# A change to a kernel

A Trainium2 kernel in raw Bass. Each change is traced through the code before it is run; then its result is given, and at the end why.

## The inputs

The reference program's inputs, by name, type and shape:

~~~text
x: float32 [64, 128, 512]
cond_1024: float32 [64, 512]
L0_cond_Wz: float32 [1024, 512]
L0_cond_bz: float32 [512]
L0_cond_Wr: float32 [1024, 512]
L0_cond_br: float32 [512]
L0_cond_Wh: float32 [1024, 512]
L0_cond_bh: float32 [512]
L0_cond_Wp: float32 [512, 512]
L0_cond_bp: float32 [512]
~~~

## The kernel

This version passes the check below. Parts that the changes do not touch are left out, as marked.

~~~python
from contextlib import ExitStack
import concourse.bass as bass
from concourse import mybir
ALU = mybir.AluOpType
ACT = mybir.ActivationFunctionType
F32 = mybir.dt.float32
F32R = mybir.dt.float32r
F16 = mybir.dt.float16
BF16 = mybir.dt.bfloat16
U32 = mybir.dt.uint32
AX_X = mybir.AxisListType.X
P = 128
CHUNK = 4
BLOCK = 8
RING = 4
R, Z, C, PROP = range(4)
GATES = 3
EXP_MASK = 0x7F800000
TOP = 14
TOP_IN = 12
FLOOR = 2.0**-47
WARM = 4
PIECES = (slice(0, 4), slice(4, 6), slice(6, 8))
PROP_SHARE = 1.75
AHEAD = 4
MAG_AT = {1: (0, 1), 3: (2, 3)}
SCALE_AT = 4
SPLIT_AT = {5: (0, 1), 6: (2, 3)}
SEVEN = range(2, 15)
A11, A12, A21, A22, S1, S2, S3, S4 = range(8)
B11, T1, T2, B21, B22, T3, T4 = range(7)
FACTORS = {1: (A11, B11), 2: (S1, T1), 3: (S2, T2), 4: (A12, B21), 5: (S4, B22), 6: (S3, T3), 7: (A22, T4)}
ORDER = [(0, 1), (0, 2), (0, 3), (0, 4), (0, 5), (0, 6), (1, 1), (0, 7), (1, 2), (1, 3), (1, 4), (1, 5), (1, 6),
         (2, 1), (2, 2), (1, 7), (2, 3), (2, 5), (2, 4), (2, 6), (2, 7)]
STAGES_AT = [((), (0, 1)), ((), (2, 3, 4)), ((), (5, 6)), ((7, 8), (9,)), ((), (10, 11, 12)), ((), (13, 14)), ((), (15, 16, 17)), ((18, 19), (20,))]
SLOT_AT = {2: (5, 6, 7, 8, 9, 10, 11), 3: (4, 5, 6, 7, 7, 8, 9)}
SLOT_AT_LATER = (1, 2, 3, 4, 5, 6, 7)
SUM_AT = {2: (5, 6, 9, 10), 3: (3, 5, 6, 6)}
SUM_AT_LATER = (0, 1, 5, 3)
SEVEN_SCALE_AT = {2: 4}
SEVEN_SCALE_AT_LATER = 0
SEVEN_MAG_AT = {2: (1, 1, 3, 3), 3: (-4, -3, -2, -1)}
SEVEN_MAG_AT_LATER = (-5, -5, -1, -1)
WSUM_AT = (2, 4, 5, 6, 7, 8, 9, 10, 11, 12, 13, 14)
def gru_kernel(nc, x, h0, wz, wr, wh, wp, biases, out):
    BLOCKS, _, KC, _, B = x.shape
    H = wp.shape[0]
    D = wr.shape[0] - H
    assert D == H == KC * P
    T = BLOCKS * BLOCK
    N = BLOCK * B
    GROUPS = GATES * KC
    PER_GROUP = 3 * KC
    PER_BLOCK = GROUPS * PER_GROUP
    BANKS = 4
    LAST = BLOCKS - 1
    HALF = BLOCK // 2
    TAIL_SHARES = [PROP_SHARE if step % CHUNK == CHUNK - 1 else 1 for step in range(BLOCK + PIECES[-1].start)]
    PLAIN = SEVEN.start * GROUPS
    BANK_A, BANK_B, BANK_C = {R: 0, Z: 3, C: 0}, 1, 2
    def group_of(n):
        if n < PLAIN:
            m, n = divmod(n, GROUPS)
            steps = slice(0, BLOCK)
        else:
            piece, n = divmod(n - PLAIN, GROUPS)
            m, steps = LAST, PIECES[piece]
        g, j = divmod(n, KC)
        return m, g, j, steps
    def piece_at(s):
        return [s in range(BLOCK)[steps] for steps in PIECES].index(True)
    def in_tail(steps):
        share, count = sum(TAIL_SHARES[:steps]) / sum(TAIL_SHARES), 0
        for piece in PIECES:
            part = (piece.stop - piece.start) / BLOCK
            count += min(int(max(share, 0) / part * PER_BLOCK + 0.001), PER_BLOCK)
            share -= part
        return count
    def groups_for(g, t):
        m, s = divmod(t, BLOCK)
        front = PLAIN + GROUPS * piece_at(s) if m == LAST else GROUPS * m
        return front + KC * (g + 1)
    def starts(t):
        m, s = divmod(t, BLOCK)
        return m <= LAST and m not in SEVEN and (s == 0 or m == LAST and s == PIECES[piece_at(s)].start)
    def issued(t):
        m, s = divmod(t, BLOCK)
        if m >= LAST - 1:
            return PER_BLOCK * SEVEN.start + in_tail(t + 1 - BLOCK * (LAST - 1))
        if m >= SEVEN.start - 1:
            return PER_BLOCK * SEVEN.start
        first = PER_BLOCK + AHEAD * PER_GROUP if m == 0 else PER_BLOCK * (m + 1)
        return first + (PER_BLOCK * (m + 2) - first) * (s + 1) // BLOCK
    def fill_of(t):
        first = issued(t - 1) if t else PER_BLOCK + AHEAD * PER_GROUP
        return first, (first + issued(t)) // 2, issued(t)
    def stages_of(t):
        m, s = divmod(t, BLOCK)
        return STAGES_AT[s] if m + 1 in SEVEN else ((), ())
    def sevens(m, g):
        return GATES * (m - SEVEN.start) + g + 1
    def x_splits(m):
        return sum(T4 + 1 if n in SEVEN else KC for n in range(m % 2, m + 1, 2))
    def slots_at(t):
        return [(m, slot) for m in SEVEN for slot, s in enumerate(SLOT_AT.get(m, SLOT_AT_LATER)) if BLOCK * (m - 2) + s == t]
    def sums_at(t):
        return [(m, slot) for m in SEVEN for slot, s in zip((T1, T2, T3, T4), SUM_AT.get(m, SUM_AT_LATER)) if BLOCK * (m - 2) + s == t]
    def mags_at(t):
        plain = [(LAST, k) for s, ks in MAG_AT.items() for k in ks if BLOCK * (LAST - 2) + s == t]
        return plain + [(m, k) for m in SEVEN for k, s in enumerate(SEVEN_MAG_AT.get(m, SEVEN_MAG_AT_LATER)) if BLOCK * (m - 2) + s == t]
    def scale_at(m):
        return SEVEN_SCALE_AT.get(m, SEVEN_SCALE_AT_LATER) if m in SEVEN else SCALE_AT
    def wsum_of(t):
        return divmod(WSUM_AT.index(t), 4) if t in WSUM_AT else (None, None)
    rows = "(k p) n -> p k n"
    w_in = {R: wr[0:D, :].rearrange(rows, p=P), Z: wz[0:D, :].rearrange(rows, p=P), C: wh[0:D, :].rearrange(rows, p=P)}
    w_rec = {R: wr[D:, :].rearrange(rows, p=P), Z: wz[D:, :].rearrange(rows, p=P),
             C: wh[D:, :].rearrange(rows, p=P), PROP: wp.rearrange(rows, p=P)}
    with ExitStack() as ctx:
        def sb(name, shape, dt=F32):
            return ctx.enter_context(nc.sbuf_tensor(name, shape, dt))
        def sem(name):
            return ctx.enter_context(nc.semaphore(name))
# ... lines 124 to 126 left out
        wrec_lo = [sb(f"wrec_lo{g}", [P, KC, H], F16) for g in range(4)]
        bias = sb("bias", [P, 4, KC])
        prop_bias = sb("prop_bias", [P, KC, B])
        x_blk = [sb(f"x_blk{n}", [P, KC, BLOCK, B]) for n in range(RING)]
        x_hi = [sb(f"x_hi{n}", [P, T4 + 1, N], F16) for n in range(2)]
        x_lo = [sb(f"x_lo{n}", [P, T4 + 1, N], F16) for n in range(2)]
        sum_a, sum_b, sum_c = (sb(f"sum_{n}", [P, 2, N // 2]) for n in "abc")
        x_part = [sb(f"x_part{n}", [P, GATES, KC, BLOCK, B]) for n in range(2)]
        def stage_in(g, k):
            if g == R:
                sums = (win_hi, win_lo)[k // 2][R][:, S1:S4 + 1].rearrange("p q k n -> p (q k n)").bitcast(F32)
                return sums[:, k % 2 * H:(k % 2 + 1) * H]
            return x_part[0][:, g].rearrange("p j s b -> p (j s b)")[:, k * H:(k + 1) * H]
        stage_rec = [x_part[1][:, g].rearrange("p j s b -> p (j s b)").rearrange("p (k n) -> p k n", k=KC) for g in range(GATES)]
        stage_rec.append(x_blk[RING - 1][:].rearrange("p k s b -> p (k s b)").rearrange("p (k n) -> p k n", k=KC))
        def win_rows(split, g, k):
            return split[g][:, k // 2:4:2, k % 2, :]
        def in_halves(ap):
            return ap.rearrange("p (n c) -> p n c", n=2)
        def win_quarter(g, jh, kh):
            return w_in[g][:, 2 * kh:2 * kh + 2, jh * (H // 2):(jh + 1) * (H // 2)]
        def x_quarter(m, kh, nh):
            return x_blk[m % RING][:, 2 * kh:2 * kh + 2, nh * HALF:(nh + 1) * HALF, :].rearrange("p k s b -> p k (s b)")
        def part_quarter(m, g, jh, nh):
            return x_part[m % 2][:, g, 2 * jh:2 * jh + 2, nh * HALF:(nh + 1) * HALF, :].rearrange("p j s b -> p j (s b)")
        early_sums = [in_halves(split[1][:, T3:T4 + 1].rearrange("p t n -> p (t n)").bitcast(F32)) for split in (x_hi, x_lo)]
        def x_sum(m, slot):
            early = m == SEVEN[0] or m == SEVEN[1] and slot in (T1, T2)
            return (early_sums if early else (sum_a[:], sum_b[:]))[slot in (T2, T4)]
        def x_factor(m, slot):
            quarter = {B11: (0, 0), B21: (1, 0), B22: (1, 1)}
            return x_quarter(m, *quarter[slot]) if slot in quarter else x_sum(m, slot)
        WSUMS = [(S1, sum_b), (S3, sum_a), (S2, sum_b), (S4, sum_c)]
        SCALED = (Z, C, R)
        HALVES = [slice(0, KC // 2), slice(KC // 2, KC)]
        WHOLE = [slice(0, KC)]
        h_even_odd = [sb("h_even", [P, KC, B]), sb("h_odd", [P, KC, B])]
        h_prop = sb("h_prop", [P, KC, B])
        h_split = sb("h_split", [P, KC, 2, B], F16)
        q_split = sb("q_split", [P, KC, 2, B], F16)
        p_split = q_split
        gate = [sb(f"gate{g}", [P, KC, B]) for g in range(4)]
        q_full = sb("q_full", [P, KC, B])
        keep = sb("keep", [P, KC, B])
        new = sb("new", [P, KC, B])
        ones = sb("ones", [P, P], BF16)
        floor = h_even_odd[0][:].rearrange("p k b -> p (k b)").bitcast(BF16)
        HS, WIN, XM = 4, 5, 5 + GATES
        mag = sb("mag", [P, XM], BF16)
        mag_win = sb("mag_win", [P, KC], BF16)
        mag_r = sb("mag_r", [P, 2], BF16)
        mag_x = [sb(f"mag_x{n}", [P, KC], BF16) for n in range(2)]
        pow2 = sb("pow2", [P, XM])
        inv_pow2 = sb("inv_pow2", [P, XM])
        scale = sb("scale", [P, XM])
        unscale = sb("unscale", [P, XM])
        seed_scale = sb("seed_scale", [P, 4])
        x_pow2 = sb("x_pow2", [P, 2])
        x_inv_pow2 = sb("x_inv_pow2", [P, 2])
        x_scale = sb("x_scale", [P, 2])
        part_unscale = sb("part_unscale", [P, 2, GATES])
        warm = sb("warm", [P, 1])
        h_scale, h_unscale = scale[:, HS:HS + 1], unscale[:, HS:HS + 1]
        acc_bank = [ctx.enter_context(nc.psum_tensor(f"acc{g}", [P, 2, KC, B], F32)) for g in range(4)]
        acc = [bank[:, 0] for bank in acc_bank]
        def mag_sum(col):
            bank = col if col < HS else col - WIN if WIN <= col < XM else PROP
            return acc_bank[bank][:, 1, 0, col:col + 1]
        x_acc = [ctx.enter_context(nc.psum_tensor(f"x_acc{n}", [P, N], F32)) for n in range(BANKS)]
        h0_loaded, bias_loaded = sem("h0_loaded"), sem("bias_loaded")
        win_loaded = [[sem(f"win_loaded{g}_{k}") for k in range(KC)] for g in range(GATES)]
        wrec_loaded = [sem(f"wrec_loaded{g}") for g in range(4)]
        x_first_loaded = [sem(f"x_first_loaded{k}") for k in range(KC)]
        x_loaded, stored = [sem(f"x_loaded{n}") for n in range(RING)], [sem(f"stored{n}") for n in range(RING)]
        floor_ready, acc_opened, warm_ready = sem("floor_ready"), sem("acc_opened"), sem("warm_ready")
        mag_ready = [sem(f"mag_ready{g}") for g in range(XM)]
        mag_reduced = [sem(f"mag_reduced{g}") for g in range(XM)]
        mag_x_ready, mag_x_reduced = sem("mag_x_ready"), sem("mag_x_reduced")
        pow2_ready, scale_ready, unscale_ready = ([sem(f"{what}_ready{g}") for g in range(XM)] for what in ("pow2", "scale", "unscale"))
        x_pow2_ready, x_scale_ready, part_unscale_ready = sem("x_pow2_ready"), sem("x_scale_ready"), sem("part_unscale_ready")
        seed_scale_ready = [sem(f"seed_scale_ready{g}") for g in range(4)]
        win_hi_ready, win_lo_ready = ([sem(f"win_{part}_ready{g}") for g in range(GATES)] for part in ("hi", "lo"))
        wrec_hi_ready, wrec_lo_ready = ([sem(f"wrec_{part}_ready{g}") for g in range(4)] for part in ("hi", "lo"))
        ones_ready, prop_bias_ready = sem("ones_ready"), sem("prop_bias_ready")
        x_hi_ready, x_lo_ready = ([sem(f"x_{part}_ready{n}") for n in range(2)] for part in ("hi", "lo"))
        x_group_summed, x_group_out = sem("x_group_summed"), sem("x_group_out")
        quarters_loaded = [sem(f"quarters_loaded{n}") for n in "abc"]
        wsum_made = sem("wsum_made")
        x_sum_made = {slot: sem(f"x_sum_made{slot}") for slot in (T1, T2, T3, T4)}
        wsum_hi_ready, wsum_lo_ready = sem("wsum_hi_ready"), sem("wsum_lo_ready")
        seven_summed = sem("seven_summed")
        first_copied, c22_begun, c12_begun, c11_out = sem("first_copied"), sem("c22_begun"), sem("c12_begun"), sem("c11_out")
        c12_out, c22_out, c21_out = sem("c12_out"), sem("c22_out"), sem("c21_out")
        seed_ready = [sem(f"seed_ready{g}") for g in range(4)]
        product_done = [sem(f"product_done{g}") for g in range(4)]
        gate_ready = [sem(f"gate_ready{g}") for g in range(4)]
        PARTS = {R: 2, Z: 1, C: 2, PROP: 2}
        q_hi_ready, q_full_ready, q_lo_ready = sem("q_hi_ready"), sem("q_full_ready"), sem("q_lo_ready")
        keep_ready, new_ready = sem("keep_ready"), sem("new_ready")
        h_new_ready, h_prop_ready = sem("h_new_ready"), sem("h_prop_ready")
        h_hi_ready, h_lo_ready = sem("h_hi_ready"), sem("h_lo_ready")
        p_hi_ready, p_lo_ready = sem("p_hi_ready"), sem("p_lo_ready")
        out_ready = sem("out_ready")
        def propagates(t):
            return t % CHUNK == CHUNK - 1 and t < T - 1
        def props_before(t):
            return t // CHUNK
        def x_loads(m):
            return 32 * (m // RING) + (16 if m % RING else 0)
        block = ctx.enter_context(nc.Block())
        @block.sync
        def _(sp):
            def load_x(m):
                sp.dma_start(x_blk[m % RING][:], x[m]).then_inc(x_loaded[m % RING], 16)
            def load_rec(g):
                sp.dma_start(stage_rec[g], w_rec[g]).then_inc(wrec_loaded[g], 16)
            for k in range(KC):
                sp.dma_start(x_blk[0][:, k], x[0, :, k]).then_inc(x_first_loaded[k], 16)
                sp.dma_start(stage_in(R, k), w_in[R][:, k, :]).then_inc(win_loaded[R][k], 16)
            sp.dma_start(bias[:], biases).then_inc(bias_loaded, 16)
            for g in (Z, C):
                for k in range(KC):
                    sp.dma_start(stage_in(g, k), w_in[g][:, k, :]).then_inc(win_loaded[g][k], 16)
            sp.dma_start(h_prop[:], h0).then_inc(h0_loaded, 16)
            load_x(1)
            for g in range(4):
                load_rec(g)
            load_x(2)
            def load_sums_first(g):
                if g:
                    sp.wait_ge(wsum_made, 4 * g)
                sp.dma_start(sum_a[:], win_quarter(g, 1, 0)).then_inc(quarters_loaded[0], 16)
                sp.dma_start(sum_b[:], win_quarter(g, 1, 1)).then_inc(quarters_loaded[1], 16)
            def load_sums_next(g):
                if g:
                    sp.wait_ge(wsum_lo_ready, 4 * g)
                sp.dma_start(sum_c[:], win_quarter(g, 0, 0)).then_inc(quarters_loaded[2], 16)
            def load_sums_last(g):
                sp.wait_ge(wsum_made, 4 * g + 3)
                sp.dma_start(sum_c[:], win_quarter(g, 0, 1)).then_inc(quarters_loaded[2], 16)
            load_sums_first(R)
            load_sums_next(R)
            sp.wait_ge(wrec_hi_ready[PROP], 2)
            sp.wait_ge(wrec_lo_ready[PROP], 2)
            load_x(3)
            def store(m, steps):
                sp.wait_ge(out_ready, BLOCK * m + steps.stop)
                sp.dma_start(out[m][:, :, steps, :], x_blk[m % RING][:, :, steps, :]).then_inc(stored[m % RING], 16)
            def load_half(m, steps):
                sp.wait_ge(stored[m % RING], 32 * (m // RING - 1) + 16 * (steps.stop // HALF))
                sp.dma_start(x_blk[m % RING][:, :, steps, :], x[m][:, :, steps, :]).then_inc(x_loaded[m % RING], 16)
            FIRST, SECOND = slice(0, HALF), slice(HALF, BLOCK)
            for m in range(LAST):
# ... lines 280 to 291 left out
                if m == 0:
                    load_sums_last(Z)
                    load_sums_first(C)
                    load_sums_next(C)
            store(LAST, slice(0, BLOCK - 1))
            store(LAST, slice(BLOCK - 1, BLOCK))
            for n in range(RING):
                sp.wait_ge(stored[n], 32 * len(range(n, BLOCKS, RING)))
        @block.scalar
        def _(act):
            def split_x(m, k):
                act.wait_ge(x_scale_ready, m + 1)
                nc.scalar.activation(x_hi[m % 2][:, k, :], x_blk[m % RING][:, k].rearrange("p s b -> p (s b)"), ACT.Copy,
                                     scale=x_scale[:, m % 2:m % 2 + 1]).then_inc(x_hi_ready[m % 2], 1)
            def copy_group(n):
                m, g, j, steps = group_of(n)
                act.wait_ge(x_group_summed, n + 1)
                unscaled = m == 0 and g == R
                if m == 0 and not unscaled:
                    act.wait_ge(part_unscale_ready, SCALED.index(g) + 1)
                elif m and j == 0:
                    act.wait_ge(part_unscale_ready, GATES + m)
                    if m == 1:
                        act.wait_ge(wrec_lo_ready[g], 1)
                cols = (steps.stop - steps.start) * B
                nc.scalar.activation(x_part[m % 2][:, g, j, steps].rearrange("p s b -> p (s b)"), x_acc[n % BANKS][:, 0:cols],
                                     ACT.Identity, bias=bias[:, g, j:j + 1],
                                     scale=1.0 if unscaled else part_unscale[:, m % 2, g:g + 1]).then_inc(x_group_out, 1)
            def split_in(g, k):
                act.wait_ge(scale_ready[WIN + g], 1)
                nc.scalar.activation(win_rows(win_hi, g, k), in_halves(stage_in(g, k)), ACT.Copy,
                                     scale=scale[:, WIN + g:WIN + g + 1]).then_inc(win_hi_ready[g], 1)
            def split_slot(m, slot):
                act.wait_ge(x_scale_ready, m + 1)
                if slot in x_sum_made:
                    act.wait_ge(x_sum_made[slot], m - SEVEN.start + 1)
                nc.scalar.activation(in_halves(x_hi[m % 2][:, slot, :]), x_factor(m, slot), ACT.Copy,
                                     scale=x_scale[:, m % 2:m % 2 + 1]).then_inc(x_hi_ready[m % 2], 1)
            def split_wsum(g, n):
                act.wait_ge(wsum_made, 4 * g + n + 1)
                slot, made = WSUMS[n]
                nc.scalar.activation(win_hi[g][:, slot], made[:], ACT.Copy, scale=scale[:, WIN + g:WIN + g + 1]).then_inc(wsum_hi_ready, 1)
            def begin_quarter(m, g, bank, jh, nh, done):
                for j in range(2):
                    nc.scalar.activation(part_quarter(m, g, jh, nh)[:, j], in_halves(x_acc[bank][:])[:, j], ACT.Identity,
                                         bias=bias[:, g, 2 * jh + j:2 * jh + j + 1],
                                         scale=part_unscale[:, m % 2, g:g + 1]).then_inc(done, 1)
            def read_stage(m, n):
# ... lines 340 to 343 left out
                if product == 1:
                    if sevens(m, g) > 1:
                        act.wait_ge(c11_out, 2 * sevens(m, g) - 2)
                    nc.scalar.copy(x_acc[BANK_B][:], x_acc[BANK_A[g]][:]).then_inc(first_copied, 1)
                elif product == 2:
                    act.wait_ge(part_unscale_ready, GATES + m)
                    begin_quarter(m, g, BANK_C, 1, 1, c22_begun)
                elif product == 3:
                    begin_quarter(m, g, BANK_A[g], 0, 1, c12_begun)
                elif product == 4:
                    begin_quarter(m, g, BANK_B, 0, 0, c11_out)
                else:
                    begin_quarter(m, g, BANK_A[g], 1, 0, c21_out)
            def split_rec(g):
                act.wait_ge(scale_ready[g], 1)
                for rows in HALVES if g == PROP else WHOLE:
                    nc.scalar.activation(wrec_hi[g][:, rows], stage_rec[g][:, rows], ACT.Copy, scale=scale[:, g:g + 1]).then_inc(wrec_hi_ready[g], 1)
            def squash(g, func, count, halves):
                act.wait_ge(product_done[g], count + 1)
                for half in halves:
                    nc.scalar.activation(gate[g][:, half, :], acc[g][:, half, :], func, scale=unscale[:, g:g + 1]).then_inc(gate_ready[g], 1)
            def seed(g, t):
# ... lines 366 to 371 left out
                if m in SEVEN:
                    if s == 0:
                        act.wait_ge(c11_out, 2 * sevens(m, g))
                        act.wait_ge(c21_out, 2 * sevens(m, g))
                    elif s == HALF:
                        act.wait_ge(c12_out, sevens(m, g))
                        act.wait_ge(c22_out, sevens(m, g))
                elif starts(t):
                    act.wait_ge(x_group_out, groups_for(g, t))
                added = x_part[t // BLOCK % 2][:, g, :, t % BLOCK, :]
                nc.scalar.activation(acc[g], added, ACT.Copy, scale=seed_scale[:, g:g + 1]).then_inc(seed_ready[g], 1)
            def seed_behind(n, gates, t):
                for g in gates:
                    if groups_for(g, t) == n + 1:
                        seed(g, t)
            def seed_prop(n):
                if n:
                    act.wait_ge(gate_ready[PROP], PARTS[PROP] * n)
                else:
                    act.wait_ge(acc_opened, 1)
                    act.wait_ge(seed_scale_ready[PROP], 1)
                    act.wait_ge(prop_bias_ready, KC)
                nc.scalar.activation(acc[PROP], prop_bias[:], ACT.Copy, scale=seed_scale[:, PROP:PROP + 1]).then_inc(seed_ready[PROP], 1)
            act.wait_ge(warm_ready, 1)
            nc.scalar.activation(warm[:], warm[:], ACT.Sigmoid)
            for k in range(KC):
                split_x(0, k)
            act.wait_ge(bias_loaded, 16)
            act.wait_ge(ones_ready, 1)
            for j in range(KC):
                nc.scalar.activation(prop_bias[:, j, :], ones[:, 0:B], ACT.Copy, scale=bias[:, PROP, j:j + 1]).then_inc(prop_bias_ready, 1)
            for k in range(KC):
                split_in(Z, k)
# ... lines 405 to 472 left out
        def _(dve):
            def flat(ap):
                return ap.rearrange("p k b -> p (k b)")
            def magnitude(col, src):
                nc.vector.tensor_reduce(mag[:, col:col + 1], src, AX_X, ALU.max, apply_absolute_value=True).then_inc(mag_ready[col], 1)
            def x_magnitude(m, k):
                nc.vector.tensor_reduce(mag_x[m % 2][:, k:k + 1], x_blk[m % RING][:, k].rearrange("p s b -> p (s b)"), AX_X, ALU.max,
                                        apply_absolute_value=True).then_inc(mag_x_ready, 1)
            def x_magnitudes(t):
                for m, k in mags_at(t):
                    dve.wait_ge(x_loaded[m % RING], x_loads(m))
                    x_magnitude(m, k)
            def powers(pow2_out, inv_out, col, done):
                nc.vector.tensor_scalar(inv_out.bitcast(U32), mag_sum(col).bitcast(U32), EXP_MASK, EXP_MASK,
                                        ALU.bitwise_and, ALU.bitwise_xor).then_inc(done, 1)
                nc.vector.tensor_scalar(pow2_out.bitcast(U32), mag_sum(col).bitcast(U32), EXP_MASK, None,
                                        ALU.bitwise_and).then_inc(done, 1)
            def make_scale(col):
                one = slice(col, col + 1)
                top = TOP_IN if col > HS else TOP
                dve.wait_ge(mag_reduced[col], 1)
                powers(pow2[:, one], inv_pow2[:, one], col, pow2_ready[col])
                dve.wait_ge(pow2_ready[col], 1)
                nc.vector.tensor_scalar(scale[:, one], inv_pow2[:, one], 2.0 ** (top - 1), None, ALU.mult).then_inc(scale_ready[col], 1)
                dve.wait_ge(pow2_ready[col], 2)
                if col >= HS:
                    nc.vector.tensor_scalar(unscale[:, one], pow2[:, one], 2.0**-top, None, ALU.mult).then_inc(unscale_ready[col], 1)
                    if col > HS:
                        dve.wait_ge(unscale_ready[col], 1)
                        nc.vector.tensor_scalar(part_unscale[:, 0, col - WIN:col - WIN + 1], unscale[:, one], x_pow2[:, 0:1], 2.0**-TOP_IN,
                                                ALU.mult, ALU.mult).then_inc(part_unscale_ready, 1)
                else:
                    nc.vector.tensor_scalar(unscale[:, one], pow2[:, one], h_unscale, 2.0**-TOP, ALU.mult,
                                            ALU.mult).then_inc(unscale_ready[col], 1)
                    dve.wait_ge(scale_ready[col], 1)
                    nc.vector.tensor_scalar(seed_scale[:, one], scale[:, one], h_scale, None, ALU.mult).then_inc(seed_scale_ready[col], 1)
            def make_x_scale(m):
                one = slice(m % 2, m % 2 + 1)
                dve.wait_ge(mag_x_reduced, m + 1)
                powers(x_pow2[:, one], x_inv_pow2[:, one], XM + m, x_pow2_ready)
                dve.wait_ge(x_pow2_ready, 2 * m + 1)
                nc.vector.tensor_scalar(x_scale[:, one], x_inv_pow2[:, one], 2.0 ** (TOP_IN - 1), None, ALU.mult).then_inc(x_scale_ready, 1)
                dve.wait_ge(x_pow2_ready, 2 * m + 2)
                if m:
                    nc.vector.tensor_scalar(part_unscale[:, m % 2, :], unscale[:, WIN:WIN + GATES], x_pow2[:, one], 2.0**-TOP_IN,
                                            ALU.mult, ALU.mult).then_inc(part_unscale_ready, 1)
            def split_in(g, k):
                dve.wait_ge(scale_ready[WIN + g], 1)
                dve.wait_ge(win_hi_ready[g], k + 1)
                nc.vector.scalar_tensor_tensor(out=win_rows(win_lo, g, k), in0=in_halves(stage_in(g, k)),
                                               scalar=scale[:, WIN + g:WIN + g + 1], in1=win_rows(win_hi, g, k), op0=ALU.mult, op1=ALU.subtract).then_inc(win_lo_ready[g], 1)
            def split_rec(g):
                dve.wait_ge(scale_ready[g], 1)
                for n, rows in enumerate(HALVES if g == PROP else WHOLE):
                    dve.wait_ge(wrec_hi_ready[g], n + 1)
                    nc.vector.scalar_tensor_tensor(out=flat(wrec_lo[g][:, rows]), in0=flat(stage_rec[g][:, rows]), scalar=scale[:, g:g + 1],
                                                   in1=flat(wrec_hi[g][:, rows]), op0=ALU.mult, op1=ALU.subtract).then_inc(wrec_lo_ready[g], 1)
            def split_x(m, k):
                dve.wait_ge(x_scale_ready, m + 1)
                dve.wait_ge(x_hi_ready[m % 2], x_splits(m) - KC + k + 1)
                nc.vector.scalar_tensor_tensor(out=x_lo[m % 2][:, k, :], in0=x_blk[m % RING][:, k].rearrange("p s b -> p (s b)"),
                                               scalar=x_scale[:, m % 2:m % 2 + 1], in1=x_hi[m % 2][:, k, :],
                                               op0=ALU.mult, op1=ALU.subtract).then_inc(x_lo_ready[m % 2], 1)
            def split_slot(m, slot):
                dve.wait_ge(x_hi_ready[m % 2], x_splits(m - 2) + slot + 1)
                nc.vector.scalar_tensor_tensor(out=in_halves(x_lo[m % 2][:, slot, :]), in0=x_factor(m, slot),
                                               scalar=x_scale[:, m % 2:m % 2 + 1], in1=in_halves(x_hi[m % 2][:, slot, :]),
                                               op0=ALU.mult, op1=ALU.subtract).then_inc(x_lo_ready[m % 2], 1)
            def split_wsum(g, n):
                dve.wait_ge(wsum_hi_ready, 4 * g + n + 1)
                slot, made = WSUMS[n]
                nc.vector.scalar_tensor_tensor(out=win_lo[g][:, slot], in0=made[:], scalar=scale[:, WIN + g:WIN + g + 1],
                                               in1=win_hi[g][:, slot], op0=ALU.mult, op1=ALU.subtract).then_inc(wsum_lo_ready, 1)
            def make_wsum(g, n):
                if n == 0:
                    dve.wait_ge(quarters_loaded[0], 16 * (g + 1))
                    dve.wait_ge(quarters_loaded[1], 16 * (g + 1))
                    out_sum, one, other, op = sum_b, sum_a, sum_b, ALU.add
                elif n == 1:
                    dve.wait_ge(quarters_loaded[2], 32 * g + 16)
                    dve.wait_ge(wsum_made, 4 * g + 1)
                    out_sum, one, other, op = sum_a, sum_c, sum_a, ALU.subtract
                elif n == 2:
                    dve.wait_ge(wsum_lo_ready, 4 * g + 1)
                    dve.wait_ge(wsum_made, 4 * g + 2)
# ... lines 558 to 563 left out
            def make_x_sum(m, slot):
                def wait_split(m, slot):
                    dve.wait_ge(x_lo_ready[m % 2], x_splits(m - 2) + slot + 1)
                if slot == T1:
                    one, other = x_quarter(m, 0, 1), x_quarter(m, 0, 0)
                    if m > SEVEN[0]:
                        wait_split(m - 1, T3)
                elif slot == T2:
                    one, other = x_quarter(m, 1, 1), x_sum(m, T1)
                    dve.wait_ge(x_sum_made[T1], m - SEVEN.start + 1)
                    if m > SEVEN[0]:
                        wait_split(m - 1, T4)
                elif slot == T3:
                    one, other = x_quarter(m, 1, 1), x_quarter(m, 0, 1)
                    if m == SEVEN[1]:
# ... lines 579 to 599 left out
                dve.wait_ge(part_unscale_ready, GATES + m)
                nc.vector.scalar_tensor_tensor(out=part_quarter(m, g, jh, 1), in0=in_halves(x_acc[bank][:]),
                                               scalar=part_unscale[:, m % 2, g:g + 1], in1=part_quarter(m, g, jh, 1),
                                               op0=ALU.mult, op1=ALU.add).then_inc(done, 1)
            nc.vector.memset(warm[:], 0.0).then_inc(warm_ready, 1)
            nc.vector.memset(ones[:], 1.0).then_inc(ones_ready, 1)
            nc.vector.memset(floor, FLOOR).then_inc(floor_ready, 1)
            for k in range(KC):
                dve.wait_ge(x_first_loaded[k], 16)
                x_magnitude(0, k)
            for k in range(KC):
                dve.wait_ge(win_loaded[Z][k], 16)
                nc.vector.tensor_reduce(mag_win[:, k:k + 1], stage_in(Z, k), AX_X, ALU.max, apply_absolute_value=True).then_inc(mag_ready[WIN + Z], 1)
                if k == 0:
                    make_x_scale(0)
                if k == 1:
                    split_x(0, 0)
            split_x(0, 1)
            make_scale(WIN + Z)
            split_x(0, 2)
            split_in(Z, 0)
            split_x(0, 3)
            split_in(Z, 1)
            for k in range(KC):
                dve.wait_ge(win_loaded[C][k], 16)
            magnitude(WIN + C, x_part[0][:, C].rearrange("p j s b -> p (j s b)"))
            for k in (2, 3):
                split_in(Z, k)
            make_scale(WIN + C)
            for n in range(2):
                dve.wait_ge(win_loaded[R][2 * n], 16)
                dve.wait_ge(win_loaded[R][2 * n + 1], 16)
                staged = (win_hi, win_lo)[n][R][:, S1:S4 + 1].rearrange("p q k n -> p (q k n)").bitcast(F32)
                nc.vector.tensor_reduce(mag_r[:, n:n + 1], staged, AX_X, ALU.max, apply_absolute_value=True).then_inc(mag_ready[WIN + R], 1)
            for k in range(KC):
                split_in(C, k)
            make_scale(WIN + R)
            dve.wait_ge(h0_loaded, 16)
            nc.vector.tensor_reduce(mag[:, HS:HS + 1], flat(h_prop[:]), AX_X, ALU.max, apply_absolute_value=True).then_inc(unscale_ready[HS], 1)
            dve.wait_ge(x_loaded[1], 16)
            x_magnitude(1, 0)
            dve.wait_ge(unscale_ready[HS], 1)
            nc.vector.tensor_scalar(mag[:, HS:HS + 1], mag[:, HS:HS + 1], 1.0, None, ALU.max).then_inc(mag_ready[HS], 1)
            x_magnitude(1, 1)
            make_scale(HS)
            x_magnitude(1, 2)
            x_magnitude(1, 3)
            split_in(R, 0)
            split_in(R, 1)
            make_x_scale(1)
            split_in(R, 2)
            split_in(R, 3)
            for k in range(KC):
                split_x(1, k)
            dve.wait_ge(wrec_loaded[R], 16)
            magnitude(R, flat(stage_rec[R]))
            dve.wait_ge(wrec_loaded[Z], 16)
            magnitude(Z, flat(stage_rec[Z]))
            make_scale(R)
            dve.wait_ge(wrec_loaded[C], 16)
            magnitude(C, flat(stage_rec[C]))
            make_scale(Z)
            split_rec(R)
            make_scale(C)
            for half in HALVES:
                nc.vector.tensor_scalar(h_prop[:, half, :], h_prop[:, half, :], h_scale, None, ALU.mult).then_inc(h_prop_ready, 1)
            for n, half in enumerate(HALVES):
                dve.wait_ge(h_prop_ready, n + 1)
                nc.vector.tensor_copy(h_split[:, half, 0, :], h_prop[:, half, :]).then_inc(h_hi_ready, 1)
            for n, half in enumerate(HALVES):
                dve.wait_ge(h_hi_ready, n + 1)
                nc.vector.tensor_tensor(h_split[:, half, 1, :], h_prop[:, half, :], h_split[:, half, 0, :],
# ... lines 672 to 674 left out
            def subtract_hi(full, split, half):
                return nc.vector.tensor_tensor(split[:, half, 1, :], full[:, half, :], split[:, half, 0, :], ALU.subtract)
            for t in range(T):
# ... lines 678 to 680 left out
                h_out = h_even_odd[t % 2]
                for n, half in enumerate(HALVES):
                    dve.wait_ge(gate_ready[R], 2 * t + n + 1)
                    nc.vector.tensor_tensor(q_split[:, half, 0, :], gate[R][:, half, :], h_in[:, half, :], ALU.mult).then_inc(q_hi_ready, 1)
                for half in HALVES:
                    nc.vector.tensor_tensor(q_full[:, half, :], gate[R][:, half, :], h_in[:, half, :], ALU.mult).then_inc(q_full_ready, 1)
                for n, half in enumerate(HALVES):
                    dve.wait_ge(q_hi_ready, 2 * t + n + 1)
                    dve.wait_ge(q_full_ready, 2 * t + n + 1)
# ... lines 690 to 696 left out
                nc.vector.scalar_tensor_tensor(out=keep[:], in0=gate[Z][:], scalar=-1.0, in1=h_in[:], op0=ALU.add,
                                               op1=ALU.mult).then_inc(keep_ready, 1)
                for n, half in enumerate(HALVES):
                    dve.wait_ge(gate_ready[C], 2 * t + n + 1)
                    nc.vector.scalar_tensor_tensor(out=new[:, half, :], in0=gate[C][:, half, :], scalar=h_scale,
# ... lines 702 to 706 left out
                if t + 1 < T:
                    for n, half in enumerate(HALVES):
                        dve.wait_ge(new_ready, 2 * t + n + 1)
                        nc.vector.tensor_tensor(split[:, half, 0, :], new[:, half, :], keep[:, half, :], ALU.subtract).then_inc(hi, 1)
                for n, half in enumerate(HALVES):
                    dve.wait_ge(new_ready, 2 * t + n + 1)
                    nc.vector.tensor_tensor(h_out[:, half, :], new[:, half, :], keep[:, half, :], ALU.subtract).then_inc(h_new_ready, 1)
                if t + 1 < T:
                    for n, half in enumerate(HALVES):
                        dve.wait_ge(hi, count + n + 1)
                        dve.wait_ge(h_new_ready, 2 * t + n + 1)
                        subtract_hi(h_out, split, half).then_inc(lo, 1)
                else:
                    dve.wait_ge(h_new_ready, 2 * t + 2)
                nc.vector.scalar_tensor_tensor(out=x_blk[m % RING][:, :, s, :], in0=h_out[:], scalar=h_unscale,
                                               in1=x_blk[m % RING][:, :, s, :], op0=ALU.mult, op1=ALU.add).then_inc(out_ready, 1)
                if m + 2 < BLOCKS and s == scale_at(m + 2):
                    make_x_scale(m + 2)
                wsum_gate, wsum_place = wsum_of(t + 1)
# ... lines 726 to 744 left out
                if prop:
                    for n, half in enumerate(HALVES):
                        dve.wait_ge(gate_ready[PROP], 2 * props + n + 1)
                        nc.vector.tensor_scalar(h_split[:, half, 0, :], gate[PROP][:, half, :], h_scale, None,
                                                ALU.mult).then_inc(h_hi_ready, 1)
                    for half in HALVES:
                        nc.vector.tensor_scalar(h_prop[:, half, :], gate[PROP][:, half, :], h_scale, None,
                                                ALU.mult).then_inc(h_prop_ready, 1)
                    for n, half in enumerate(HALVES):
                        dve.wait_ge(h_hi_ready, 2 * t + n + 3)
                        dve.wait_ge(h_prop_ready, 2 * props + n + 3)
# ... lines 756 to 758 left out
        def _(pe):
            def x_product(g, j, m, k, part, bank, steps):
                weights, values = ((win_hi, x_hi), (win_hi, x_lo), (win_lo, x_hi))[part]
                cols = (steps.stop - steps.start) * B
                return nc.tensor.matmul(x_acc[bank][:, 0:cols], weights[g][:, 2 * (j // 2) + k // 2, k % 2, j % 2 * P:(j % 2 + 1) * P],
                                        values[m % 2][:, k, steps.start * B:steps.stop * B],
                                        start=k == 0 and part == 0, stop=k == KC - 1 and part == 2)
            def add_magnitude(col, of):
                return nc.tensor.matmul(mag_sum(col), ones[:], of,
                                        start=False, stop=False, skip_group_check=True)
            def reduce_magnitude(col):
                pe.wait_ge(mag_ready[col], 1)
                if col < PROP:
                    pe.wait_ge(pow2_ready[WIN + col], 2)
                elif col == PROP:
                    pe.wait_ge(x_pow2_ready, 4)
                elif col == HS:
                    pe.wait_ge(x_pow2_ready, 2)
                add_magnitude(col, mag[:, col:col + 1]).then_inc(mag_reduced[col], 1)
            def reduce_x_magnitude(m):
                pe.wait_ge(mag_x_ready, KC * (m + 1))
                if m == 1:
                    pe.wait_ge(pow2_ready[HS], 2)
                elif m:
                    pe.wait_ge(seed_ready[PROP], props_before(BLOCK * (m - 2) + scale_at(m)) + 1)
                for k in range(KC):
                    mm = add_magnitude(XM + m, mag_x[m % 2][:, k:k + 1])
                mm.then_inc(mag_x_reduced, 1)
            def fill(first, last):
                for i in range(first, last):
# ... lines 789 to 791 left out
                    if c == 0:
                        if m and n == min(GROUPS * m, PLAIN):
                            pe.wait_ge(x_hi_ready[m % 2], x_splits(m))
                            pe.wait_ge(x_lo_ready[m % 2], x_splits(m))
# ... lines 796 to 803 left out
            def stage(m, n):
                g, product = ORDER[n]
                count = sevens(m, g)
                slot_w, slot_x = FACTORS[product]
                if n == 0 and m == SEVEN[0]:
                    pe.wait_ge(x_group_out, PLAIN)
                if m in SEVEN[:2] and g == R:
                    pe.wait_ge(x_hi_ready[m % 2], x_splits(m - 2) + slot_x + 1)
                    pe.wait_ge(x_lo_ready[m % 2], x_splits(m - 2) + slot_x + 1)
                elif n == 0:
                    pe.wait_ge(x_hi_ready[m % 2], x_splits(m))
                    pe.wait_ge(x_lo_ready[m % 2], x_splits(m))
                if m == SEVEN[0] and slot_w >= S1:
                    place = [slot for slot, _ in WSUMS].index(slot_w)
                    pe.wait_ge(wsum_hi_ready, 4 * g + place + 1)
                    pe.wait_ge(wsum_lo_ready, 4 * g + place + 1)
                if product == 1:
                    bank, freed = BANK_A[g], {R: count - 1, Z: count - 3, C: count - 2}[g]
                    if freed > 0:
                        pe.wait_ge(c21_out, 2 * freed)
                elif product == 2:
                    bank = BANK_C
                    if count > 1:
                        pe.wait_ge(c12_out, count - 1)
                elif product == 3:
                    bank = BANK_A[g]
                    pe.wait_ge(first_copied, count)
                elif product == 4:
                    bank = BANK_B
                    pe.wait_ge(first_copied, count)
                elif product == 5:
                    bank = BANK_C
                    pe.wait_ge(c22_begun, 2 * count)
                elif product == 6:
                    bank = BANK_A[g]
                    pe.wait_ge(c12_begun, 2 * count)
                else:
                    bank = BANK_A[g]
                    pe.wait_ge(c22_out, count)
                for j in range(2):
                    for k in range(2):
                        for part in range(3):
                            weights, values = ((win_hi, x_hi), (win_hi, x_lo), (win_lo, x_hi))[part]
                            mm = nc.tensor.matmul(in_halves(x_acc[bank][:])[:, j], weights[g][:, slot_w, k, j * P:(j + 1) * P],
                                                  in_halves(values[m % 2][:, slot_x, :])[:, k],
                                                  start=product in (1, 2) and (j, k, part) == (0, 0, 0), stop=False, skip_group_check=True)
                mm.then_inc(seven_summed, 1)
            def keep_going(count):
                for n in range(count):
                    nc.tensor.matmul(x_acc[BANKS - 1][:], ones[:], floor, start=True, stop=True)
            pe.wait_ge(ones_ready, 1)
            pe.wait_ge(floor_ready, 1)
            for g in range(4):
                mm = nc.tensor.matmul(acc_bank[g][:].rearrange("p n k b -> p (n k b)"), ones[:], floor, start=True, stop=False,
                                      skip_group_check=True)
            mm.then_inc(acc_opened, 1)
            keep_going(WARM)
            for k in range(KC):
                pe.wait_ge(x_first_loaded[k], 16)
                pe.wait_ge(win_loaded[R][k], 16)
                for j in range(KC):
                    mm = nc.tensor.matmul(x_acc[j][:], stage_in(R, k)[:, j * P:(j + 1) * P], x_blk[0][:, k].rearrange("p s b -> p (s b)"),
                                          start=k == 0, stop=k == KC - 1)
                    if k == KC - 1:
                        mm.then_inc(x_group_summed, 1)
                    if (k, j) == (1, 1):
                        reduce_x_magnitude(0)
                    if (k, j) == (2, 1):
                        pe.wait_ge(mag_ready[WIN + Z], KC)
                        for n in range(KC):
                            mm = add_magnitude(WIN + Z, mag_win[:, n:n + 1])
                        mm.then_inc(mag_reduced[WIN + Z], 1)
            for k in range(KC):
                pe.wait_ge(x_hi_ready[0], k + 1)
                pe.wait_ge(x_lo_ready[0], k + 1)
                pe.wait_ge(win_hi_ready[Z], k + 1)
                pe.wait_ge(win_lo_ready[Z], k + 1)
                for j in range(KC):
                    if k == 0:
                        pe.wait_ge(x_group_out, j + 1)
                    for part in range(3):
                        mm = x_product(Z, j, 0, k, part, j, slice(0, BLOCK))
                    if k == KC - 1:
                        mm.then_inc(x_group_summed, 1)
                if k == 0:
                    reduce_magnitude(WIN + C)
                if k == 2:
                    pe.wait_ge(mag_ready[WIN + R], 2)
                    for n in range(2):
                        mm = add_magnitude(WIN + R, mag_r[:, n:n + 1])
                    mm.then_inc(mag_reduced[WIN + R], 1)
            reduce_magnitude(HS)
            pe.wait_ge(win_hi_ready[C], KC)
            pe.wait_ge(win_lo_ready[C], KC)
            fill(2 * KC * PER_GROUP, (2 * KC + 1) * PER_GROUP)
            reduce_x_magnitude(1)
            fill((2 * KC + 1) * PER_GROUP, PER_BLOCK)
            pe.wait_ge(win_hi_ready[R], KC)
# ... lines 902 to 909 left out
            def rec(g, weights, values, k_of, lo):
                for k in k_of:
                    for j in range(KC):
                        mm = nc.tensor.matmul(acc[g][:, j, :], weights[g][:, k, j * P:(j + 1) * P], values[:, k, lo, :],
                                              start=False, stop=False, skip_group_check=True)
                return mm
            LOW, HIGH = range(KC)[HALVES[0]], range(KC)[HALVES[1]]
            for t in range(T):
# ... lines 918 to 959 left out
                if t == 1:
                    reduce_magnitude(PROP)
                if m + 2 < BLOCKS and s == scale_at(m + 2):
                    reduce_x_magnitude(m + 2)
                if propagates(t):
# ... lines 965 to 968 left out
                    if props == 0:
                        pe.wait_ge(wrec_hi_ready[PROP], 2)
                        pe.wait_ge(wrec_lo_ready[PROP], 2)
                    if m + 2 < BLOCKS and s > scale_at(m + 2):
                        pe.wait_ge(x_pow2_ready, 2 * (m + 3))
                    pe.wait_ge(seed_ready[PROP], props + 1)
# ... lines 975 to 989 left out
def kernel(x, cond_1024, L0_cond_Wz, L0_cond_bz, L0_cond_Wr, L0_cond_br, L0_cond_Wh, L0_cond_bh, L0_cond_Wp, L0_cond_bp):
# ... lines 991 to 993 left out
    B, T, D = x.shape
# ... lines 995 to 997 left out
    h0_laid = np.asarray(cond_1024).reshape(B, kc, P).transpose(2, 1, 0)
    biases = np.stack([np.asarray(b).reshape(kc, P).T for b in (L0_cond_br, L0_cond_bz, L0_cond_bh, L0_cond_bp)], axis=1)
    given = {"x": x_laid, "h0": h0_laid, "wz": L0_cond_Wz, "wr": L0_cond_Wr, "wh": L0_cond_Wh, "wp": L0_cond_Wp, "biases": biases}
    arrays = {f"{n}_dram": np.ascontiguousarray(np.asarray(a)) for n, a in given.items()}
    nc = bacc.Bacc("TRN2", target_bir_lowering=False, num_devices=1)
    args = [nc.dram_tensor(n, a.shape, mybir.dt.from_np(a.dtype), kind="ExternalInput").ap() for n, a in arrays.items()]
    out = nc.dram_tensor("out_dram", x_laid.shape, F32, kind="ExternalOutput").ap()
# ... lines 1005 to 1009 left out
~~~

## The check

Each version is built for the chip and then run in the instruction-level simulator with its race detector on. The run must end, and the outputs must be finite and agree with the reference within bounds. A version can fail by a data race, a semaphore race, a deadlock, NaN or inf, wrong values, a read of memory that it has not written, or a refusal by the build. The simulator fills memory that was never written with NaN and refuses most reads of bytes that still belong to an earlier tile.

## Change 1, to the kernel above

~~~diff
--- before.py
+++ after.py
@@ -22,6 +22,7 @@
 WARM = 4
 PIECES = (slice(0, 4), slice(4, 6), slice(6, 8))
 PROP_SHARE = 1.75
+FIRST_PARTS = 2
 AHEAD = 4
 MAG_AT = {1: (0, 1), 3: (2, 3)}
 SCALE_AT = 4
@@ -33,9 +34,9 @@
 ORDER = [(0, 1), (0, 2), (0, 3), (0, 4), (0, 5), (0, 6), (1, 1), (0, 7), (1, 2), (1, 3), (1, 4), (1, 5), (1, 6),
          (2, 1), (2, 2), (1, 7), (2, 3), (2, 5), (2, 4), (2, 6), (2, 7)]
 STAGES_AT = [((), (0, 1)), ((), (2, 3, 4)), ((), (5, 6)), ((7, 8), (9,)), ((), (10, 11, 12)), ((), (13, 14)), ((), (15, 16, 17)), ((18, 19), (20,))]
-SLOT_AT = {2: (5, 6, 7, 8, 9, 10, 11), 3: (4, 5, 6, 7, 7, 8, 9)}
+SLOT_AT = {2: (5, 6, 6, 8, 8, 9, 10), 3: (4, 5, 6, 7, 7, 8, 9)}
 SLOT_AT_LATER = (1, 2, 3, 4, 5, 6, 7)
-SUM_AT = {2: (5, 6, 9, 10), 3: (3, 5, 6, 6)}
+SUM_AT = {2: (4, 5, 6, 9), 3: (3, 5, 6, 6)}
 SUM_AT_LATER = (0, 1, 5, 3)
 SEVEN_SCALE_AT = {2: 4}
 SEVEN_SCALE_AT_LATER = 0
@@ -240,13 +241,26 @@
                 sp.dma_start(x_blk[m % RING][:], x[m]).then_inc(x_loaded[m % RING], 16)
             def load_rec(g):
                 sp.dma_start(stage_rec[g], w_rec[g]).then_inc(wrec_loaded[g], 16)
-            for k in range(KC):
+            def load_first_x(k):
                 sp.dma_start(x_blk[0][:, k], x[0, :, k]).then_inc(x_first_loaded[k], 16)
-                sp.dma_start(stage_in(R, k), w_in[R][:, k, :]).then_inc(win_loaded[R][k], 16)
+            def load_in(g, k, parts=1):
+                for n in range(parts):
+                    cols = slice(n * H // parts, (n + 1) * H // parts)
+                    sp.dma_start(stage_in(g, k)[:, cols], w_in[g][:, k, cols]).then_inc(win_loaded[g][k], 16)
+            load_first_x(0)
+            load_in(R, 0, FIRST_PARTS)
+            load_first_x(1)
+            load_first_x(2)
+            load_in(R, 1)
+            load_first_x(3)
+            load_in(Z, 0)
+            load_in(R, 2)
+            for k in (1, 2, 3):
+                load_in(Z, k)
+            load_in(R, 3)
             sp.dma_start(bias[:], biases).then_inc(bias_loaded, 16)
-            for g in (Z, C):
-                for k in range(KC):
-                    sp.dma_start(stage_in(g, k), w_in[g][:, k, :]).then_inc(win_loaded[g][k], 16)
+            for k in range(KC):
+                load_in(C, k)
             sp.dma_start(h_prop[:], h0).then_inc(h0_loaded, 16)
             load_x(1)
             for g in range(4):
@@ -627,7 +641,7 @@
                 split_in(Z, k)
             make_scale(WIN + C)
             for n in range(2):
-                dve.wait_ge(win_loaded[R][2 * n], 16)
+                dve.wait_ge(win_loaded[R][2 * n], 16 if n else 16 * FIRST_PARTS)
                 dve.wait_ge(win_loaded[R][2 * n + 1], 16)
                 staged = (win_hi, win_lo)[n][R][:, S1:S4 + 1].rearrange("p q k n -> p (q k n)").bitcast(F32)
                 nc.vector.tensor_reduce(mag_r[:, n:n + 1], staged, AX_X, ALU.max, apply_absolute_value=True).then_inc(mag_ready[WIN + R], 1)
@@ -860,15 +874,18 @@
             keep_going(WARM)
             for k in range(KC):
                 pe.wait_ge(x_first_loaded[k], 16)
-                pe.wait_ge(win_loaded[R][k], 16)
                 for j in range(KC):
+                    if k == 0 and j * FIRST_PARTS % KC == 0:
+                        pe.wait_ge(win_loaded[R][0], 16 * (j * FIRST_PARTS // KC + 1))
+                    elif j == 0:
+                        pe.wait_ge(win_loaded[R][k], 16)
                     mm = nc.tensor.matmul(x_acc[j][:], stage_in(R, k)[:, j * P:(j + 1) * P], x_blk[0][:, k].rearrange("p s b -> p (s b)"),
                                           start=k == 0, stop=k == KC - 1)
                     if k == KC - 1:
                         mm.then_inc(x_group_summed, 1)
                     if (k, j) == (1, 1):
                         reduce_x_magnitude(0)
-                    if (k, j) == (2, 1):
+                    if (k, j) == (2, 2):
                         pe.wait_ge(mag_ready[WIN + Z], KC)
                         for n in range(KC):
                             mm = add_magnitude(WIN + Z, mag_win[:, n:n + 1])
~~~

### Trace

1. The diff in order.
   - A new constant `FIRST_PARTS = 2`.
   - `SLOT_AT[2]` and `SUM_AT[2]` change. These are the steps at which block 2's x factors are split (x_hi[0], x_lo[0]) and its sums made (`early_sums`, in x_hi[1]/x_lo[1] slots T3 and T4).
   - SP's opening loads are reordered, and `stage_in(R, 0)` is loaded by two DMAs, both incrementing `win_loaded[R][0]`.
   - DVE's wait before `mag_r` becomes 32 for k = 0.
   - PE's wait on `win_loaded[R][k]` moves into the j loop. For k = 0 it is split by j.
   - PE's reduction of `mag_win` moves from (2, 1) to (2, 2).

2. Are the new loads legal in shape? KC = 4 is fixed by `HALVES` and the stage patterns, so H = 512. With `parts=2`, cols are 0:256 and 256:512, each a [128, 256] fp32 destination inside the [P, H] view `stage_in(R, 0)`. Together they cover all 512 columns without overlap. `parts=1` gives 0:512, as before. Every (g, k) is still loaded once: R 0, 1, 2, 3; Z 0, 1, 2, 3; C 0 to 3; and x 0 to 3. Nothing is left unwritten.

3. Can the new load order hang? None of these SP loads has a wait in front of it, so all are issued whatever the other engines do. PE at k = 1 needs x 1 and R 1. After (1, 1) it calls `reduce_x_magnitude(0)`, which needs four x magnitudes, and those wait only on `x_first_loaded`. `make_x_scale(0)` on DVE follows the reduction of Z column 0 and needs `mag_x_reduced`, which PE gives at (1, 1) without needing Z. At (2, 2) PE needs `mag_ready[WIN + Z]` at 4, and DVE reaches that after `make_x_scale(0)` and `split_x(0, 0)`, which needs ACT's hi half. ACT waits on `x_scale_ready` only. No cycle appears in these lines.

4. Does moving the Z reduction to (2, 2) change a result? The matmuls go to `mag_sum(WIN + Z)` in an acc bank opened earlier with `start=True`, and they use `start=False`. The x_acc groups are in other banks. The name `mm` is rebound, but at (2, 2) `mm.then_inc(x_group_summed, 1)` does not apply, because that needs k = 3. Only the position changes.

5. Block 2's sums: T1 at t = 4, T2 at 5, T3 at 6, T4 at 9. Its splits: B11 at 5, T1 and T2 at 6, B21 and B22 at 8, T3 at 9, T4 at 10. Each sum is made at an earlier step than its split. T1's sum reads x_blk[2], and DVE has already waited for that load before the magnitudes at t = 1. It writes x_hi[1] slots T3 and T4, while block 1 uses only slots 0 to 3 there.

6. T1 and T3 share `early_sums[0]`. Can T3's sum at t = 6 overwrite T1 before T1's split at t = 6 has read it? The body that guards T3 is partly left out (`make_x_sum`), and so is the place in the step loop that orders splits and sums. The later blocks show the same coincidence for the other buffer: `SUM_AT_LATER` puts T4 at 3 and `SLOT_AT_LATER` puts T2 at 3, both in sum_b. A T4 sum ahead of T2's split on DVE would destroy T2 or wait on itself, so splits precede sums within a step there. The final guard line is not printed, so this point is not settled by the text, but no printed line shows a fault.

7. Block 3 reuses `early_sums`. T1's sum at t = 11 waits for block 2's T3 split, now at t = 9. T2's sum at t = 13 waits for the T4 split, now at t = 10. Both come earlier in DVE's order. The split order by slot is still 0 to 6 (5, 6, 6, 8, 8, 9, 10 never decreases), so thresholds of the form `x_splits(m - 2) + slot + 1` still name the intended split. PE's stage for block 2 uses T3 in product 6 at t = 10 and T4 in product 7 at t = 11, after the splits at 9 and 10.

8. DVE's wait `16 if n else 16 * FIRST_PARTS`: for n = 0 it asks for 32 on `win_loaded[R][0]`, which is the whole of both DMAs, and 16 on `win_loaded[R][1]`. For n = 1 it asks for 16 on k = 2 and on k = 3. Each of these equals the total posted, so it is met only by full completion.

9. PE's waits at k = 0: `j * FIRST_PARTS % KC == 0` holds for j = 0 (0) and j = 2 (4). At j = 0 the wait is `16 * (0 + 1)` = 16, and at j = 2 it is `16 * (4 // 4 + 1)` = 32. For j = 0 and 1 the matmul reads columns 0:256, the first DMA's. For j = 2 and 3 it reads 256:512, the second DMA's. For k above 0 the wait falls at j = 0 and is 16, the single DMA's total.

10. Does 16 at j = 0 mean that the first DMA has landed? SP issues both parts back to back in `load_in`, with no wait between, and both do `.then_inc(win_loaded[g][k], 16)`. The Trainium skill's DMA page says that the 16 is made up of separate increments from up to 16 DMA engines that finish independently, and that with two DMAs in flight on one semaphore a wait for the first's 16 can be filled partly by the second's early completions. For example, 12 from part 0 and 4 from part 1 reach 16 while four of part 0's engines are still writing. The same page says that completion is not FIFO per issuing engine, so sharing SP's queue does not close it.

11. Does another line close it? `x_first_loaded[0]` covers x only. The warm-up matmuls touch `ones` and `floor`. The 32 at j = 2 comes after the j = 0 and j = 1 matmuls have been issued. So nothing orders part 0's writes before those two reads except the ambiguous 16. Elsewhere the printed code does put a wait between two such transfers: `load_sums_last` waits for `wsum_made` before its second use of `quarters_loaded[2]`.

12. Weighing. The prologue order, the shapes and the Z reduction close. The step table closes as far as it is printed. What remains is the wait of 16 on `win_loaded[R][0]`, which increments of either of two unordered DMAs can meet. It sits in the first product of the kernel, ahead of any effect of the table change. Unordered reads of `stage_in(R, 0)` would be its consequence, but the fault is in the semaphore itself. The forecast is a semaphore race. The remaining doubt is whether the detector treats two DMAs of one queue as ordered.

Verdict before the run: it fails with a semaphore race (chance of passing: 17 in 100).

### Result

The version failed with a semaphore race.

~~~text
SemaphoreRace: PE (I-9267) waits for semaphore $102 win_loaded0_0 >= 16, which can be met by SP (I-53) (incremented it to 16) and also by SP (I-54) (incremented it to 32): on hardware the wait may pass after either.
~~~

## Trying a fix

Step 10 found this fault: `win_loaded0_0` is `win_loaded[R][0]`, PE's 16 is the wait at j = 0, and SP's I-53 and I-54 are evidently the two column halves, reaching 16 and 32. Each half needs its own semaphore, awaited by PE and DVE.

~~~diff
--- before.py
+++ after.py
@@ -197,4 +197,5 @@
         h0_loaded, bias_loaded = sem("h0_loaded"), sem("bias_loaded")
         win_loaded = [[sem(f"win_loaded{g}_{k}") for k in range(KC)] for g in range(GATES)]
+        first_loaded = [win_loaded[R][0]] + [sem(f"first_loaded{n}") for n in range(1, FIRST_PARTS)]
         wrec_loaded = [sem(f"wrec_loaded{g}") for g in range(4)]
         x_first_loaded = [sem(f"x_first_loaded{k}") for k in range(KC)]
@@ -247,5 +248,5 @@
                 for n in range(parts):
                     cols = slice(n * H // parts, (n + 1) * H // parts)
-                    sp.dma_start(stage_in(g, k)[:, cols], w_in[g][:, k, cols]).then_inc(win_loaded[g][k], 16)
+                    sp.dma_start(stage_in(g, k)[:, cols], w_in[g][:, k, cols]).then_inc(first_loaded[n] if n else win_loaded[g][k], 16)
             load_first_x(0)
             load_in(R, 0, FIRST_PARTS)
@@ -642,5 +643,6 @@
             make_scale(WIN + C)
             for n in range(2):
-                dve.wait_ge(win_loaded[R][2 * n], 16 if n else 16 * FIRST_PARTS)
+                for loaded in win_loaded[R][2:3] if n else first_loaded:
+                    dve.wait_ge(loaded, 16)
                 dve.wait_ge(win_loaded[R][2 * n + 1], 16)
                 staged = (win_hi, win_lo)[n][R][:, S1:S4 + 1].rearrange("p q k n -> p (q k n)").bitcast(F32)
@@ -877,5 +879,5 @@
                 for j in range(KC):
                     if k == 0 and j * FIRST_PARTS % KC == 0:
-                        pe.wait_ge(win_loaded[R][0], 16 * (j * FIRST_PARTS // KC + 1))
+                        pe.wait_ge(first_loaded[j * FIRST_PARTS // KC], 16)
                     elif j == 0:
                         pe.wait_ge(win_loaded[R][k], 16)
~~~

Each half now posts 16 on its own semaphore, so PE's waits at j = 0 and j = 2, and both DVE waits for n = 0, can be met only by the intended half. One semaphore is added: the printed list comes to 146, so 147 fits the 256 unless many are reserved. The larger doubt is the new step table: T3's sum and T1's split share t = 6, and their order rests on left-out lines. Chance of passing: 83 in 100.

The patched version passed the check.

The run confirms that separate semaphores for the two halves remove the race and that no second fault shows under this check; the patched version was not run on a chip. The patch cures the fault and gives up nothing of the change: the split load, the load order and the tables stay. The t = 6 order of T3's sum and T1's split still rests on left-out lines, but this check found no fault there.

## Why change 1 failed

The deciding rule comes from the Trainium skill's DMA page: engines finish independently, so with two DMAs in flight on one semaphore a count of 16 does not show that the first has landed; the sum of both increments shows that both have.

Before the change, one DMA posted 16 to `win_loaded[R][0]`, so 16 was the total. On a chip, matmuls j = 0 and 1 could read unlanded weights; that was not run for this kernel.

The trace in hindsight. The forecast was right, for the right cause. Step 10 decided it, using the 16 worked out in step 9; step 11 looked for a closing line and found none.

Step 2 is false in "KC = 4 is fixed by `HALVES`": `HALVES` uses `KC // 2` and `KC`, so it fixes no value. KC = 4 follows from lines such as `for k in (2, 3)` and the `k // 2:4:2` in `win_rows`. H = 512 and the halves of 256 stand.

Step 3's "ACT waits on `x_scale_ready` only" leaves out `act.wait_ge(warm_ready, 1)`, which ACT must pass first. DVE posts that with its first memset, before any wait of its own, so no cycle follows.

Step 6 rested on left-out lines and an inference from `SUM_AT_LATER`. The patched version keeps the tables, the load order and the Z reduction at (2, 2), and it passed, so the check found no fault in them; the guard lines themselves are still not printed. Step 12's doubt about two DMAs on one queue is settled by the message.

To carry over. When several DMAs, such as the parts of one load, are in flight together on one semaphore, check every wait on it: a wait for the full total is sound. A wait for one part needs a semaphore of its own, or the other DMA must be ordered after that wait or after the increments that it counts.
